# A change to a kernel

A Trainium2 kernel in raw Bass. Each change is traced through the code before it is run; then its result is given, and at the end why.

## The inputs

From the reference program:

~~~python
kernel_name = 'mk_flamingo_gated_d1_seqx_r4_356c52'
~~~

The reference program's inputs, by name, type and shape:

~~~text
x: float32 [32, 128, 512]
ctx_2048: float32 [32, 128, 512]
g_xattn: float32 [1]
g_ffn: float32 [1]
L0_xattn_q_w: float32 [512, 512]
L0_xattn_q_b: float32 [512]
L0_xattn_k_w: float32 [512, 512]
L0_xattn_k_b: float32 [512]
L0_xattn_v_w: float32 [512, 512]
L0_xattn_v_b: float32 [512]
L0_xattn_k_img_w: float32 [512, 512]
L0_xattn_k_img_b: float32 [512]
L0_xattn_v_img_w: float32 [512, 512]
L0_xattn_v_img_b: float32 [512]
L0_xattn_o_w: float32 [512, 512]
L0_xattn_o_b: float32 [512]
L0_xattn_norm_q_w: float32 [512]
L0_xattn_norm_k_w: float32 [512]
L0_xattn_norm_k_img_w: float32 [512]
L0_ffn_W_fc: float32 [2048, 512]
L0_ffn_W_proj: float32 [512, 2048]
~~~

## The kernel

This version passes the check below. Parts that the changes do not touch are left out, as marked.

~~~python
from contextlib import ExitStack
import concourse.bass as bass
from concourse import mybir
F32 = mybir.dt.float32
F16 = mybir.dt.float16
BF16 = mybir.dt.bfloat16
ALU = mybir.AluOpType
ACT = mybir.ActivationFunctionType
AX = mybir.AxisListType
RMAX = bass.bass_isa.ReduceOp.max
P = 128
LN_EPS = 1e-5
QK_EPS = 1e-6
FFN_EPS = 2.0 ** -23
TINY = 1e-30
GROUP = 64
TERNARY_CLIP = 1.001171767711639404296875e-08
X_SCALE = 2.0 ** 10
W_MAX = 2.0 ** 10
C_MAX = 2.0 ** 14
QK_SCALE = 2.0 ** 10
V_SCALE = 2.0 ** -18
LOG_P_SCALE = 9.70406052783923
R_MAX = 181.0
def gated_cross_attention_kernel(nc, x, ctx_t, gains, wq_t, wk_t, wv_t, wo_t, q_b, k_b, o_b, norm_q, norm_k, v_b,
                                 w_fc_t, w_proj_t, out):
    NT = x.shape[0]
    D = x.shape[2]
    C = D // P
    HID = w_fc_t.shape[2]
    M = HID // P
    HD = 32
    H = D // HD
    J = 4
    NG = NT // J
    R = 2 * P
    UP = 4
    LAG = 4
    NU = HID * D // (P * 512)
    TERN = 8
    TD = 5
    TABS = 6
    TAHEAD = 4
    assert C == 4 and M == 4 * UP and H == 16 and NT % J == 0 and J * TERN == 2 * NU
    stack = ExitStack()
    with stack:
        def sb(name, shape, dt=F32):
            return stack.enter_context(nc.sbuf_tensor(name, shape, dt))
        def sem(name):
            return stack.enter_context(nc.semaphore(name))
        def sems(name, n):
            return [sem(f"{name}{i}") for i in range(n)]
        banks = [stack.enter_context(nc.psum_tensor(f"bank{i}", [P, 512], F32)) for i in range(8)]
# ... lines 54 to 154 left out
        big = sb("big", [P, 4 * C * 512])
        stage = [big[:, s * 2048:(s + 1) * 2048] for s in range(4)]
        ht_hi, ht_lo = ([big[:, o + 4096 * i:o + 4096 * i + 2048].bitcast(F16) for i in range(2)] for o in (0, 2048))
        before_out = [out_sb[i // 2][:, i % 2 * 256:(i % 2 + 1) * 256].bitcast(BF16) for i in range(4)]
        abs_w = [sb(f"abs_w{i}", [P, 512], BF16)[:, :] for i in range(TABS - 2)] + before_out[0:2]
        t_scale = [sb(f"t_scale{i}", [P, 512], BF16)[:, :] for i in range(TD - 1)] + before_out[2:3]
        t_mask = [sb(f"t_mask{i}", [P, 512], BF16)[:, :] for i in range(TD - 1)] + before_out[3:4]
        vb_wide = x1[0][:, :].rearrange("p (c k) -> p c k", c=C)
        ob_in = x1[1]
        nk_in = x1[2]
        consts_ready = sem("consts_ready")
        zeros_ready = sem("zeros_ready")
        small_in = sem("small_in")
        stage_in = sems("stage_in", 4)
        w_top_part, w_top_spread, w_top_ready, w_scale_ready, w_hi_ready = (
            sem(n) for n in ("w_top_part", "w_top_spread", "w_top_ready", "w_scale_ready", "w_hi_ready"))
        w_lo_ready = sems("w_lo_ready", 4)
        w_step_ready = sem("w_step_ready")
        gain_ready, vb_ready, wov_done, setup_dve = (sem(n) for n in ("gain_ready", "vb_ready", "wov_done", "setup_dve"))
        abs_ready, sign_ready, gsum_done, tscale_ready, tmax_ready, tmask_ready, tsigned_ready, tern_ready = (
            sem(n) for n in ("abs_ready", "sign_ready", "gsum_done", "tscale_ready", "tmax_ready", "tmask_ready",
                             "tsigned_ready", "tern_ready"))
        fc_top_part, fc_top_spread, fc_top_ready, ffn_consts = (
            sem(n) for n in ("fc_top_part", "fc_top_spread", "fc_top_ready", "ffn_consts"))
        x_in = sems("x_in", 4)
        ctx_in = sems("ctx_in", 2)
        out_free = sems("out_free", 2)
        dve_step = sem("dve_step")
        ln1_ready, ln1_rstd_ready, xn_ready, xt_done, xhi_ready, xlo_ready = (
            sem(n) for n in ("ln1_ready", "ln1_rstd_ready", "xn_ready", "xt_done", "xhi_ready", "xlo_ready"))
        ctx_part_ready, ctx_spread, ctx_top_ready, ctx_step_ready, ctx_scale_ready, chi_ready, clo_ready = (
            sem(n) for n in ("ctx_part_ready", "ctx_spread", "ctx_top_ready", "ctx_step_ready", "ctx_scale_ready",
                             "chi_ready", "clo_ready"))
        q_done, k_done, v_done, o_done = (sem(n) for n in ("q_done", "k_done", "v_done", "o_done"))
        qraw_ready, kraw_ready, qss_ready, kss_ready = (
            sem(n) for n in ("qraw_ready", "kraw_ready", "qss_ready", "kss_ready"))
        qms_ready, qrms_ready, qn_ready, kms_ready, krms_ready, kn_ready = (
            sem(n) for n in ("qms_ready", "qrms_ready", "qn_ready", "kms_ready", "krms_ready", "kn_ready"))
        qt_done, kt_done, qhi_ready, qlo_ready, khi_ready, klo_ready, vhi_ready, vlo_ready = (
            sem(n) for n in ("qt_done", "kt_done", "qhi_ready", "qlo_ready", "khi_ready", "klo_ready", "vhi_ready",
                             "vlo_ready"))
        s_done = sem("s_done")
        top_ready, bias_ready, exp_ready, pt_done, phi_ready, plo_ready, pv_done = (
            sem(n) for n in ("top_ready", "bias_ready", "exp_ready", "pt_done", "phi_ready", "plo_ready", "pv_done"))
        pinv_ready, attn_ready, at_done, ahi_ready, alo_ready = (
            sem(n) for n in ("pinv_ready", "attn_ready", "at_done", "ahi_ready", "alo_ready"))
        xb_ready, x1_ready, ln2_ready, ln2_rstd_ready, x1n_ready, ft_done, fhi_ready, flo_ready = (
            sem(n) for n in ("xb_ready", "x1_ready", "ln2_ready", "ln2_rstd_ready", "x1n_ready", "ft_done", "fhi_ready",
                             "flo_ready"))
        up_done, relu_ready, hhi_ready, h_ready, hlo_ready, hh_ready, hsum_ready = (
            sem(n) for n in ("up_done", "relu_ready", "hhi_ready", "h_ready", "hlo_ready", "hh_ready", "hsum_ready"))
        hms_ready, hrms_ready, hgain_ready = (sem(n) for n in ("hms_ready", "hrms_ready", "hgain_ready"))
        hss_done = sem("hss_done")
        down_done, out_ready = (sem(n) for n in ("down_done", "out_ready"))
        block = stack.enter_context(nc.Block())
        def need(eng, s, n):
            if not isinstance(n, int) or n > 0:
                eng.wait_ge(s, n)
        def held(eng, n):
            if not isinstance(n, int):
                eng.compute_val(n)
            return n
        def piece(t, f):
            return UP * t - 2 * UP + f
        def pairs_before(g, j):
            return 2 * g + j // 2 - 1
        def last_slot(t):
            return isinstance(t, int) and t == NT - 1
        def units(t, place, tern):
            if not tern:
                return ()
            if t < 2:
                here = (place,) if t or place > 1 else () if place == 0 else (0, 1)
            else:
                here = (2 * place, 2 * place + 1) if place < 4 else ()
            return [TERN * t + n for n in here]
        def ternary_place(n):
            if n < NU:
                return w1[:, n // 4, (n % 4) * 512:(n % 4 + 1) * 512]
            return w2[:, n - NU, :]
        def ternary_stage(b):
            return (b, 2) if b < 4 else (2 + b % 2, 3 + (b - 4) // 2)
        @block.sync
        def _(sp):
            def load_tile(t, b):
                need(sp, xb_ready, t - 3)
                sp.dma_start(x_sb[b][:, :], x[bass.ds(t, 1), :, :]).then_inc(x_in[b], 16)
                need(sp, clo_ready, t - 1)
                sp.dma_start(ctx_sb[b % 2][:, :], ctx_t[bass.ds(t, 1), :, :]).then_inc(ctx_in[b % 2], 16)
            def load_ternary(b):
                if b < 4:
                    sp.wait_ge(w_lo_ready[b], 1)
                    if b == 3:
                        sp.wait_ge(wov_done, 1)
                else:
                    sp.wait_ge(sign_ready, 4 * (b - 2) + 4)
                s = ternary_stage(b)[0]
                src = w_fc_t[:, b, :] if b < 4 else w_proj_t[:, (b - 4) * 4:(b - 3) * 4, :]
                sp.dma_start(stage[s], src).then_inc(stage_in[s], 16)
            def store(t, i):
                sp.wait_ge(out_ready, t + 1)
                sp.dma_start(out[bass.ds(t, 1), :, :], out_sb[i % 2][:, :]).then_inc(out_free[i % 2], 16)
            sp.dma_start(x_sb[0][:, :], x[0:1, :, :]).then_inc(x_in[0], 16)
            sp.dma_start(ctx_sb[0][:, :], ctx_t[0:1, :, :]).then_inc(ctx_in[0], 16)
            for s, w in enumerate((wq_t, wk_t, wv_t, wo_t)):
                sp.dma_start(stage[s], w).then_inc(stage_in[s], 16)
                if s == 1:
                    for dst, src in ((gain_in, gains), (qb_sb, q_b), (kb_sb, k_b), (qk_norm, norm_q), (nk_in, norm_k),
                                     (ob_in, o_b), (vb_col, v_b)):
                        sp.dma_start(dst[:, :], src).then_inc(small_in, 16)
                    load_tile(1, 1)
            load_ternary(0)
            load_ternary(1)
            load_tile(2, 2)
            load_ternary(2)
            load_ternary(3)
            load_tile(3, 3)
            load_tile(4, 0)
            load_ternary(4)
            load_ternary(5)
            load_tile(5, 1)
            load_ternary(6)
            load_ternary(7)
            load_tile(6, 2)
            def round_of(g):
                for j in range(J):
                    t = J * g + j
                    if not isinstance(t, int) or t + 3 < NT:
                        load_tile(t + 3, (j + 3) % 4)
                    store(t - LAG, j)
            with sp.Fori(1, NG - 1) as g:
                round_of(g)
            round_of(NG - 1)
            for i in range(LAG):
                store(NT - LAG + i, i)
            for i in range(2):
                sp.wait_ge(out_free[i], 16 * (NT // 2 + 1))
        @block.tensor
        def _(pe):
            def transpose4(dst, src, done):
                for c in range(C):
                    last = nc.tensor.transpose(dst[:, c * P:(c + 1) * P], src[:, c * P:(c + 1) * P], ident[:, :])
                last.then_inc(done, 1)
            def project(dst, hi, lo, w, done):
                for c in range(C):
                    col = slice(c * P, (c + 1) * P)
                    nc.tensor.matmul(dst[:, :], hi[:, col], w_hi[w][:, c, :], start=(c == 0), stop=False)
                    nc.tensor.matmul(dst[:, :], hi[:, col], w_lo[w][:, c, :], start=False, stop=False)
                    last = nc.tensor.matmul(dst[:, :], lo[:, col], w_hi[w][:, c, :], start=False, stop=(c == C - 1))
                last.then_inc(done, 1)
            def spread(dst, column, done):
                nc.tensor.matmul(dst[:, 0:P], column.to_broadcast([P, P]), ident[:, :], start=True,
                                 stop=True).then_inc(done, 1)
            def ffn_up(g, j, f, dst, banks=1):
                t, i, n = J * g + j, (j // 2 + 1) % 2, UP * (j % 2) + f
                if n == 0:
                    pe.wait_ge(flo_ready, t)
                    need(pe, hms_ready, pairs_before(g, j))
                need(pe, relu_ready, piece(t, f) - banks + 1)
                for u in range(2):
                    m = 2 * n + u
                    half = slice(u * R, (u + 1) * R)
                    for c in range(C):
                        w = w1[:, c, m * P:(m + 1) * P]
                        nc.tensor.matmul(dst[:, half], w, ft_hi[i][:, c, :], start=(c == 0), stop=False)
                        last = nc.tensor.matmul(dst[:, half], w, ft_lo[i][:, c, :], start=False, stop=(c == C - 1))
                last.then_inc(up_done, 1)
            def ffn_down(g, j, p, dst, waits=1):
                i, sums = j // 2, j % 2 == 0 and p == (3 if waits == 4 else 1)
                if j % 2 == 0 and (p == 0 or waits == 4):
                    n = 2 * (3 - p) if waits == 4 else 0
                    pe.wait_ge(hlo_ready, piece(J * g + j, 0) - n)
                if sums:
                    pe.wait_ge(hsum_ready, (2 * UP - 1) * pairs_before(g, j))
                    pe.wait_ge(relu_ready, piece(J * g + j, 0))
                for m in range(4 * p, 4 * p + 4):
                    row = slice(m * R + j % 2 * P, m * R + j % 2 * P + P)
                    nc.tensor.matmul(dst[:, :], ht_hi[i][:, row], w2[:, m, :], start=(m == 0), stop=False)
                    last = nc.tensor.matmul(dst[:, :], ht_lo[i][:, row], w2[:, m, :], start=False, stop=(m == M - 1))
                    if p == 3 and m == M - 1:
                        last.then_inc(down_done, 1)
                    if sums:
                        square_sum(m % 4).then_inc(hss_done, 1)
            def square_sum(n):
                i, u = n // 2, n % 2
                return nc.tensor.matmul(up_ps[:, i:i + 1], hh_sum[:, u * R + i * P:u * R + (i + 1) * P], ones_col[:, :],
                                        start=(u == 0), stop=(u == 1))
            def ternary(n):
                pe.wait_ge(abs_ready, n + 1)
                need(pe, tscale_ready, n)
                need(pe, relu_ready, piece(n // TERN, 0))
                nc.tensor.matmul(up_ps[:, :], group_ones[:, :], abs_w[n % TABS], start=True, stop=True).then_inc(gsum_done, 1)
            def normed_rows(t, dst):
                pe.wait_ge(x1n_ready, t + 1)
                transpose4(dst, x1n, ft_done)
            def values_of(t, b):
                pe.wait_ge(plo_ready, 4 * t + b + 1)
                for u in range(4):
                    h = slice((4 * u + b) * HD, (4 * u + b + 1) * HD)
                    q = slice(u * P, (u + 1) * P)
                    nc.tensor.matmul(mix_ps[:, h], pt_hi[b % 2][:, q], v_hi[:, h], start=True, stop=False)
                    nc.tensor.matmul(mix_ps[:, h], pt_hi[b % 2][:, q], v_lo[:, h], start=False, stop=False)
                    last = nc.tensor.matmul(mix_ps[:, h], pt_lo[b % 2][:, q], v_hi[:, h], start=False, stop=True)
                last.then_inc(pv_done, 1)
            def probs_t(t, b):
                pe.wait_ge(exp_ready, 4 * t + b + 1)
                transpose4((tr_a, tr_b)[b % 2], p_sb[b], pt_done)
            def project_out(t):
                if isinstance(t, int) and t == 0:
                    pe.wait_ge(w_lo_ready[3], 1)
                pe.wait_ge(alo_ready, t + 1)
                project(o_ps, at_hi, at_lo, 3, o_done)
            def spread_weight(s, dst):
                pe.wait_ge(w_top_part, s + 1)
                if s == 0:
                    pe.wait_ge(ctx_top_ready, 1)
                else:
                    pe.wait_ge(w_top_ready, s)
                spread(dst, w_top[:, s:s + 1], w_top_spread)
            def constant_row():
                pe.wait_ge(vb_ready, 1)
                pe.wait_ge(stage_in[3], 16)
                for c in range(C):
                    last = nc.tensor.matmul(mix_ps[:, :], vb_wide[:, c, :], stage[3][:, c * D:(c + 1) * D], start=(c == 0),
                                            stop=(c == C - 1))
                last.then_inc(wov_done, 1)
            def slot(g, j, tern, up, down):
                t = J * g + j
                more, first = not last_slot(t), isinstance(t, int) and t == 0
                pe.wait_ge(qn_ready, t + 1)
                if first:
                    pe.wait_ge(xlo_ready, 1)
                else:
                    pe.wait_ge(alo_ready, t)
                transpose4(tr_a, qn, qt_done)
                if not first:
                    project_out(t - 1)
                pe.wait_ge(kn_ready, t + 1)
                if more:
                    pe.wait_ge(ctx_top_ready, t + 2)
                transpose4(tr_b, kn, kt_done)
                if down:
                    ffn_down(g, j, 0, mix_ps)
                if tern and t == 2:
                    pe.wait_ge(fc_top_part, 1)
                    spread(up_ps, fc_top[:, :], fc_top_spread)
                    pe.wait_ge(fc_top_ready, 1)
                for n in units(t, 0, tern):
                    ternary(n)
                if more:
                    pe.wait_ge(xn_ready, t + 2)
                    pe.wait_ge(qlo_ready, t + 1)
                    transpose4(tr_a, xn, xt_done)
                pe.wait_ge(qlo_ready, t + 1)
                pe.wait_ge(klo_ready, t + 1)
                pe.wait_ge(qraw_ready, t + 1)
                pe.wait_ge(kraw_ready, t + 1)
                pe.wait_ge(vlo_ready, t + 1)
                need(pe, x1_ready, t)
                for u in range(4):
                    col = slice(u * P, (u + 1) * P)
                    for n, (q, k) in enumerate(((qt_hi, kt_hi), (qt_hi, kt_lo), (qt_lo, kt_hi))):
                        for b in range(4):
                            row = slice(b * HD, (b + 1) * HD)
                            last = nc.tensor.matmul(score_ps[b][:, col], q[row, col], k[row, col], start=(n == 0),
                                                    stop=(n == 2))
                last.then_inc(s_done, 1)
                if first:
                    spread_weight(3, up_ps)
                    constant_row()
                    pe.wait_ge(w_top_ready, 4)
                if not first:
                    normed_rows(t - 1, tr_b)
                for p in range(1, 4):
                    if down:
                        ffn_down(g, j, p, mix_ps)
                    for n in units(t, p, tern):
                        ternary(n)
                if more:
                    pe.wait_ge(xlo_ready, t + 2)
                probs_t(t, 0)
                for n in units(t, 4, tern):
                    ternary(n)
                if up:
                    if tern:
                        pe.wait_ge(tscale_ready, TERN * t + TERN)
                        pe.wait_ge(tern_ready, NU)
                    ffn_up(g, j, 0, up_ps)
                need(pe, flo_ready, t)
                probs_t(t, 1)
                if more:
                    project(q_ps, xt_hi, xt_lo, 0, q_done)
                if down:
                    pe.wait_ge(out_ready, t - LAG + 1)
                elif first:
                    pe.wait_ge(setup_dve, 1)
                else:
                    pe.wait_ge(attn_ready, t)
                values_of(t, 0)
                probs_t(t, 2)
                values_of(t, 1)
                for n in units(t, 5, tern):
                    ternary(n)
                if up:
                    ffn_up(g, j, 1, up_ps)
                probs_t(t, 3)
                values_of(t, 2)
                if more:
                    pe.wait_ge(clo_ready, t + 2)
                    project(k_ps, ct_hi, ct_lo, 1, k_done)
                values_of(t, 3)
                for n in units(t, 6, tern):
                    ternary(n)
                if up:
                    ffn_up(g, j, 2, up_ps)
                if not (isinstance(t, int) and t + 2 >= NT):
                    pe.wait_ge(ctx_part_ready, t + 3)
                    spread(tr_b, ctx_part[:, :], ctx_spread)
                pe.wait_ge(attn_ready, t + 1)
                transpose4(tr_a, attn, at_done)
                if more:
                    project(v_ps, ct_hi, ct_lo, 2, v_done)
                for n in units(t, 7, tern):
                    ternary(n)
                if up:
                    ffn_up(g, j, 3, up_ps)
            pe.wait_ge(consts_ready, 5)
            pe.wait_ge(ctx_part_ready, 1)
            spread(tr_b, ctx_part[:, :], ctx_spread)
            pe.wait_ge(xn_ready, 1)
            transpose4(tr_a, xn, xt_done)
            spread_weight(0, tr_b)
            spread_weight(1, tr_b)
            pe.wait_ge(w_lo_ready[0], 1)
            pe.wait_ge(xlo_ready, 1)
            project(q_ps, xt_hi, xt_lo, 0, q_done)
            spread_weight(2, tr_b)
            pe.wait_ge(w_lo_ready[1], 1)
            pe.wait_ge(clo_ready, 1)
            project(k_ps, ct_hi, ct_lo, 1, k_done)
            pe.wait_ge(w_top_ready, 3)
            pe.wait_ge(ctx_part_ready, 2)
            spread(tr_b, ctx_part[:, :], ctx_spread)
            pe.wait_ge(w_lo_ready[2], 1)
            project(v_ps, ct_hi, ct_lo, 2, v_done)
            for j in range(J):
                slot(0, j, True, j >= 2, False)
            pe.wait_ge(tern_ready, 2 * NU)
            with pe.Fori(1, NG - 1) as g:
                for j in range(J):
                    slot(g, j, False, True, True)
            for j in range(J):
                slot(NG - 1, j, False, True, True)
            project_out(NT - 1)
            for p in range(4):
                ffn_down(NG, 0, p, mix_ps)
            pe.wait_ge(klo_ready, NT)
            normed_rows(NT - 1, tr_b)
            for p in range(4):
                ffn_down(NG, 1, p, tr_a)
            for j in range(2):
                for f in range(UP):
                    ffn_up(NG, j, f, score_ps[f], 4)
            pe.wait_ge(out_ready, NT - 3)
            for p in range(4):
                ffn_down(NG, 2, p, mix_ps, 4)
            pe.wait_ge(out_ready, NT - 2)
            for p in range(4):
                ffn_down(NG, 3, p, tr_a)
        @block.scalar
        def _(act):
            def copy_hi(dst, src, done, scale=1.0):
                nc.scalar.activation(dst, src, ACT.Copy, scale=scale).then_inc(done, 1)
            def x_hi(t):
                act.wait_ge(xt_done, t + 1)
                need(act, q_done, t)
                copy_hi(xt_hi[:, :], tr_a[:, :], xhi_ready)
            def context_hi(t, par):
                act.wait_ge(ctx_scale_ready, t + 1)
                need(act, v_done, t)
                nc.scalar.activation(ct_hi[:, :], ctx_sb[par][:, :], ACT.Identity,
                                     scale=ctx_scale[:, :]).then_inc(chi_ready, 1)
            def square_sum(t, raw, raw_ready, n, total, done):
                act.wait_ge(raw_ready, t + 1)
                need(act, done, t)
                nc.scalar.activation(square_out[n][:, :], raw[:, :], ACT.Square,
                                     accum_out=total[:, :]).then_inc(done, 1)
            def v_hi_of(t):
                act.wait_ge(v_done, t + 1)
                need(act, pv_done, 4 * t)
                copy_hi(v_hi[:, :], v_ps[:, :], vhi_ready, V_SCALE)
            def relu_hi(g, j, f, src):
                t = J * g + j
                k = piece(t, f)
                n = UP * (j % 2) + f
                act.wait_ge(up_done, k + 1)
                need(act, h_ready, k - 1)
                need(act, hhi_ready, k - 1)
                nc.scalar.activation(relu_sb[f % 2][:, :], src[:, :], ACT.Relu, scale=relu_scale[:, :]).then_inc(relu_ready, 1)
                act.wait_ge(relu_ready, k + 1)
                nc.scalar.activation(ht_hi[(j // 2 + 1) % 2][:, n * 512:(n + 1) * 512], relu_sb[f % 2][:, :],
                                     ACT.Square).then_inc(hhi_ready, 1)
            def squares(g, j, f):
                k, n = piece(J * g + j, f), UP * (j % 2) + f
                act.wait_ge(h_ready, k + 1)
                if n == 0:
                    need(act, hss_done, 4 * pairs_before(g, j))
                    dst = hh_sum
                else:
                    need(act, hsum_ready, (2 * UP - 1) * pairs_before(g, j) + max(0, n - 2))
                    dst = hh_sb[f % 2]
                nc.scalar.activation(dst[:, :], h_sb[f % 2][:, :], ACT.Square).then_inc(hh_ready, 1)
            def ternary(n):
                if n >= 2 * NU:
                    return
                s, loads = ternary_stage(n // 4)
                if n % 4 == 0:
                    act.wait_ge(stage_in[s], 16 * loads)
                src = stage[s][:, (n % 4) * 512:(n % 4 + 1) * 512]
                need(act, gsum_done, n - TABS + 1)
                need(act, tmask_ready, n - TABS + 1)
                nc.scalar.activation(abs_w[n % TABS], src, ACT.Abs, scale=2.0).then_inc(abs_ready, 1)
                nc.scalar.activation(ternary_place(n), src, ACT.Sign).then_inc(sign_ready, 1)
            def normed_hi(t, j):
                act.wait_ge(ft_done, t + 1)
                nc.scalar.activation(ft_hi[j // 2][:, :, j % 2 * P:(j % 2 + 1) * P],
                                     tr_b[:, :].rearrange("p (c t) -> p c t", c=C), ACT.Copy).then_inc(fhi_ready, 1)
# ... lines 582 to 592 left out
            def probs_hi(t, b):
                act.wait_ge(pt_done, 4 * t + b + 1)
                need(act, pv_done, 4 * t + b - 1)
                copy_hi(pt_hi[b % 2][:, :], (tr_a, tr_b)[b % 2][:, :], phi_ready)
            def weight_hi(s):
                act.wait_ge(w_scale_ready, s + 1)
                nc.scalar.activation(w_hi[s][:, :, :].rearrange("p c n -> p (c n)"), stage[s], ACT.Identity,
                                     scale=w_scale[:, s:s + 1]).then_inc(w_hi_ready, 1)
            def slot(g, j, tern, up, down):
# ... lines 602 to 611 left out
                if more and not first:
                    context_hi(t + 1, (j + 1) % 2)
                for n in units(t, 0, tern):
                    ternary(n + TAHEAD)
                if more:
                    x_hi(t + 1)
                if first:
                    context_hi(1, 1)
                exps(t, 0)
                for n in units(t, 1, tern):
                    ternary(n + TAHEAD)
                exps(t, 1)
                if first:
                    weight_hi(3)
                if not first:
                    normed_hi(t - 1, (j - 1) % J)
                for n in units(t, 2, tern):
                    ternary(n + TAHEAD)
                exps(t, 2)
                probs_hi(t, 0)
                exps(t, 3)
                for n in units(t, 3, tern):
                    ternary(n + TAHEAD)
                probs_hi(t, 1)
                if up:
# ... lines 637 to 639 left out
                    squares(g, j, 0)
                for n in units(t, 4, tern):
                    ternary(n + TAHEAD)
                probs_hi(t, 2)
                if more:
# ... lines 645 to 648 left out
                if up:
                    squares(g, j, 1)
                for n in units(t, 5, tern):
                    ternary(n + TAHEAD)
                if more:
                    square_sum(t + 1, k_raw, kraw_ready, 1, k_ss, kss_ready)
                if up:
                    relu_hi(g, j, 2, up_ps)
                for n in units(t, 6, tern):
                    ternary(n + TAHEAD)
                act.wait_ge(at_done, t + 1)
                need(act, o_done, t)
# ... lines 661 to 665 left out
                if up:
                    relu_hi(g, j, 3, up_ps)
                for n in units(t, 7, tern):
                    ternary(n + TAHEAD)
            for s in range(3):
                weight_hi(s)
# ... lines 672 to 679 left out
            for n in range(TAHEAD):
                ternary(n)
            v_hi_of(0)
            for j in range(J):
# ... lines 684 to 698 left out
        def _(dve):
            def sub_lo(dst, src, hi, hi_ready, n, done):
                dve.wait_ge(hi_ready, n)
                nc.vector.tensor_tensor(dst, src, hi, ALU.subtract).then_inc(done, 1)
            def row_stats(src, raw, mv, pair, done, n):
                first = held(dve, 4 * n + 1)
                nc.vector.bn_stats(raw[:, :], src).then_inc(done, 1)
                dve.wait_ge(consts_ready, 5)
                dve.wait_ge(done, first)
                nc.vector.bn_aggr(mv[:, :], raw[:, :]).then_inc(done, 1)
                dve.wait_ge(done, 4 * n + 2)
                nc.vector.tensor_scalar(pair[:, 0:1], mv[:, 0:1], -1.0, None, ALU.mult).then_inc(done, 1)
                nc.vector.tensor_scalar(pair[:, 1:2], mv[:, 1:2], LN_EPS, X_SCALE ** -2, ALU.add,
                                        ALU.mult).then_inc(done, 1)
            def x_stats(t, b, times):
                dve.wait_ge(x_in[b], 16 * times)
                need(dve, xn_ready, t)
                row_stats(x_sb[b][:, :], ln1_raw, ln1_mv, ln1_in, ln1_ready, t)
            def context_max(t, par, times):
                dve.wait_ge(ctx_in[par], 16 * times)
                need(dve, ctx_spread, t)
                nc.vector.tensor_reduce(ctx_part[:, :], ctx_sb[par][:, :], AX.X, ALU.max,
                                        apply_absolute_value=True).then_inc(ctx_part_ready, 1)
            def context_top(t):
                dve.wait_ge(ctx_spread, t + 1)
                need(dve, ctx_step_ready, 3 * t)
                nc.vector.tensor_reduce(ctx_top[:, :], tr_b[:, 0:P], AX.X, ALU.max).then_inc(ctx_top_ready, 1)
            def output_scale(par, top):
                return nc.vector.tensor_scalar(o_unscale[par][:, :], top[:, :], TINY, o_unscale0[:, :], ALU.max, ALU.mult)
            def context_scale(t, par):
                dve.wait_ge(ctx_top_ready, t + 1)
                need(dve, chi_ready, t)
                need(dve, clo_ready, t)
                need(dve, kraw_ready, t)
                need(dve, x1_ready, t - 1)
                nc.vector.tensor_scalar(ctx_step[:, :], ctx_top[:, :], TINY, 1.0 / C_MAX, ALU.max,
                                        ALU.mult).then_inc(ctx_step_ready, 1)
                nc.vector.tensor_scalar(k_unscale[:, :], ctx_top[:, :], TINY, k_unscale0[:, :], ALU.max,
                                        ALU.mult).then_inc(ctx_step_ready, 1)
                if isinstance(t, int) and t == 0:
                    nc.vector.tensor_copy(ctx_top0[:, :], ctx_top[:, :]).then_inc(ctx_step_ready, 1)
                else:
                    output_scale(par, ctx_top).then_inc(ctx_step_ready, 1)
                dve.wait_ge(ctx_step_ready, 3 * t + 3)
                nc.vector.reciprocal(ctx_scale[:, :], ctx_step[:, :]).then_inc(ctx_scale_ready, 1)
            def x_lo(t):
                need(dve, q_done, t)
                sub_lo(xt_lo[:, :], tr_a[:, :], xt_hi[:, :], xhi_ready, t + 1, xlo_ready)
            def context_lo(t, par):
                dve.wait_ge(chi_ready, t + 1)
                dve.wait_ge(ctx_scale_ready, t + 1)
                need(dve, v_done, t)
                nc.vector.scalar_tensor_tensor(out=ct_lo[:, :], in0=ctx_sb[par][:, :], scalar=ctx_scale[:, :],
                                               in1=ct_hi[:, :], op0=ALU.mult, op1=ALU.subtract).then_inc(clo_ready, 1)
            def q_out(t):
                dve.wait_ge(q_done, t + 1)
                need(dve, qn_ready, t)
                nc.vector.scalar_tensor_tensor(out=q_raw[:, :], in0=q_ps[:, :], scalar=q_unscale[:, :], in1=qb_sb[:, :],
                                               op0=ALU.mult, op1=ALU.add).then_inc(qraw_ready, 1)
            def k_out(t):
                dve.wait_ge(k_done, t + 1)
                need(dve, kn_ready, t)
                nc.vector.scalar_tensor_tensor(out=k_raw[:, :], in0=k_ps[:, :], scalar=k_unscale[:, :], in1=kb_sb[:, :],
                                               op0=ALU.mult, op1=ALU.add).then_inc(kraw_ready, 1)
            def k_norm(t):
                dve.wait_ge(krms_ready, t + 1)
                need(dve, kt_done, t)
                nc.vector.scalar_tensor_tensor(out=kn[:, :], in0=k_raw[:, :], scalar=k_rms[:, :], in1=qk_norm[:, :],
                                               op0=ALU.mult, op1=ALU.mult).then_inc(kn_ready, 1)
            def v_lo_of(t):
                dve.wait_ge(vhi_ready, t + 1)
                need(dve, pv_done, 4 * t)
                nc.vector.scalar_tensor_tensor(out=v_lo[:, :], in0=v_ps[:, :], scalar=V_SCALE, in1=v_hi[:, :],
                                               op0=ALU.mult, op1=ALU.subtract).then_inc(vlo_ready, 1)
            def hidden(g, j, f):
                k = piece(J * g + j, f)
                dve.wait_ge(relu_ready, k + 1)
                need(dve, hh_ready, k - 1)
                need(dve, hlo_ready, k - 1)
                nc.vector.tensor_tensor(h_sb[f % 2][:, :], relu_sb[f % 2][:, :], relu_sb[f % 2][:, :],
                                        ALU.mult).then_inc(h_ready, 1)
            def hidden_lo(g, j, f):
                k = piece(J * g + j, f)
                n = UP * (j % 2) + f
                i = (j // 2 + 1) % 2
                dve.wait_ge(h_ready, k + 1)
                sub_lo(ht_lo[i][:, n * 512:(n + 1) * 512], h_sb[f % 2][:, :], ht_hi[i][:, n * 512:(n + 1) * 512], hhi_ready,
                       k + 1, hlo_ready)
            def ffn_out(g, j, src):
                dve.wait_ge(down_done, J * g + j - LAG + 1)
                dve.wait_ge(hgain_ready, pairs_before(g, j))
                dve.wait_ge(out_free[j % 2], 16 * (2 * g - 1 + j // 2))
                nc.vector.scalar_tensor_tensor(out=out_sb[j % 2][:, :], in0=src[:, :], scalar=h_gain[:, j % 2:j % 2 + 1],
                                               in1=x1[j][:, :], op0=ALU.mult, op1=ALU.add).then_inc(out_ready, 1)
            def hidden_mean_square(g, j):
                n = pairs_before(g, j)
                dve.wait_ge(hss_done, 4 * n)
                nc.vector.tensor_scalar(h_ms[:, :], up_ps[:, 0:2], ms_scale[:, :], FFN_EPS, ALU.mult,
                                        ALU.add).then_inc(hms_ready, 1)
            def ternary(n):
                dve.wait_ge(gsum_done, n + 1)
                need(dve, tsigned_ready, n - TD + 1)
                nc.vector.tensor_scalar(t_scale[n % TD], up_ps[:, :], 0.5 / GROUP, TERNARY_CLIP, ALU.mult,
                                        ALU.max).then_inc(tscale_ready, 1)
                dve.wait_ge(tscale_ready, n + 1)
                need(dve, tern_ready, n - TD + 1)
                nc.vector.tensor_tensor(t_mask[n % TD], abs_w[n % TABS], t_scale[n % TD], ALU.is_gt).then_inc(tmask_ready, 1)
                if n < NU:
                    need(dve, tmax_ready, n)
                    nc.vector.tensor_tensor(scale_top[:, :], scale_top[:, :], t_scale[n % TD], ALU.max).then_inc(tmax_ready, 1)
            def normed_lo(t, j):
                dve.wait_ge(fhi_ready, t + 1)
                col = slice(j % 2 * P, (j % 2 + 1) * P)
                nc.vector.tensor_tensor(ft_lo[j // 2][:, :, col], tr_b[:, :].rearrange("p (c t) -> p c t", c=C),
                                        ft_hi[j // 2][:, :, col], ALU.subtract).then_inc(flo_ready, 1)
            def score_top(t, b):
                if b == 0:
                    dve.wait_ge(s_done, t + 1)
                    need(dve, exp_ready, 4 * t)
                nc.vector.tensor_reduce(s_top[:, b:H:4], score_ps[b][:, :].rearrange("p (u k) -> p u k", k=P), AX.X,
                                        ALU.max).then_inc(top_ready, 1)
                dve.wait_ge(top_ready, 4 * t + b + 1)
                nc.vector.tensor_scalar(exp_bias[:, b:H:4], s_top[:, b:H:4], neg_exp_scale[:, :], LOG_P_SCALE, ALU.mult,
                                        ALU.add).then_inc(bias_ready, 1)
            def probs_lo(t, b):
                need(dve, pv_done, 4 * t + b - 1)
                sub_lo(pt_lo[b % 2][:, :], (tr_a, tr_b)[b % 2][:, :], pt_hi[b % 2][:, :], phi_ready, 4 * t + b + 1, plo_ready)
            def x1_out(t, j):
                dve.wait_ge(o_done, t + 1)
                dve.wait_ge(xb_ready, t + 1)
                nc.vector.scalar_tensor_tensor(out=x1[j][:, :], in0=o_ps[:, :], scalar=o_unscale[j % 2][:, :], in1=xb[:, :],
                                               op0=ALU.mult, op1=ALU.add).then_inc(x1_ready, 1)
            def x1_stats(t, j):
                dve.wait_ge(x1_ready, t + 1)
                need(dve, x1n_ready, t)
                row_stats(x1[j][:, :], ln2_raw, ln2_mv, ln2_in, ln2_ready, t)
            def attention(t):
                dve.wait_ge(pv_done, 4 * t + 4)
                dve.wait_ge(pinv_ready, t + 1)
                need(dve, at_done, t)
                nc.vector.tensor_tensor(attn[:, :].rearrange("p (h d) -> p h d", d=HD),
                                        mix_ps[:, :].rearrange("p (h d) -> p h d", d=HD),
                                        p_inv[:, :].unsqueeze(2).to_broadcast([P, H, HD]), ALU.mult).then_inc(attn_ready, 1)
            step = [0]
            def chain(ins):
                step[0] += 1
                ins.then_inc(dve_step, 1)
                dve.wait_ge(dve_step, step[0])
            def weight_max(s):
                dve.wait_ge(stage_in[s], 16)
                nc.vector.tensor_reduce(w_top[:, s:s + 1], stage[s], AX.X, ALU.max,
                                        apply_absolute_value=True).then_inc(w_top_part, 1)
            def weight_scale(s, spread):
                dve.wait_ge(w_top_spread, s + 1)
                nc.vector.tensor_reduce(w_top_all[:, s:s + 1], spread[:, 0:P], AX.X, ALU.max).then_inc(w_top_ready, 1)
                dve.wait_ge(w_top_ready, s + 1)
                nc.vector.tensor_scalar(w_step[:, s:s + 1], w_top_all[:, s:s + 1], TINY, 1.0 / W_MAX, ALU.max,
                                        ALU.mult).then_inc(w_step_ready, 1)
                dve.wait_ge(w_step_ready, s + 1)
                nc.vector.reciprocal(w_scale[:, s:s + 1], w_step[:, s:s + 1]).then_inc(w_scale_ready, 1)
            def weight_lo(s):
                dve.wait_ge(w_scale_ready, s + 1)
                dve.wait_ge(w_hi_ready, s + 1)
                nc.vector.scalar_tensor_tensor(out=w_lo[s][:, :, :].rearrange("p c n -> p (c n)"), in0=stage[s],
                                               scalar=w_scale[:, s:s + 1],
                                               in1=w_hi[s][:, :, :].rearrange("p c n -> p (c n)"), op0=ALU.mult,
                                               op1=ALU.subtract).then_inc(w_lo_ready[s], 1)
            def output_constants():
                weight_scale(3, up_ps)
                dve.wait_ge(gain_ready, 1)
                chain(nc.vector.tensor_tensor(tmp_c[:, 0:1], w_step[:, 2:3], w_step[:, 3:4], ALU.mult))
                chain(nc.vector.tensor_scalar(o_unscale0[:, :], tmp_c[:, 0:1], gain[:, 0:1], 1.0 / (V_SCALE * C_MAX), ALU.mult,
                                              ALU.mult))
                chain(output_scale(0, ctx_top0))
            def constant_row():
                dve.wait_ge(wov_done, 1)
                chain(nc.vector.tensor_tensor(o_const[:, :], mix_ps[:, :], ob_in[:, :], ALU.add))
                chain(nc.vector.tensor_scalar(o_const[:, :], o_const[:, :], gain[:, 0:1], None, ALU.mult))
                nc.vector.memset(tmp_c[:, 2:3], 0.0).then_inc(setup_dve, 1)
            def next_stats(t, g, j):
                x_stats(t, j % 4, g + 1 + j // J)
                context_max(t, j % 2, 2 * g + 1 + j // 2)
            def ffn_scales():
                dve.wait_ge(fc_top_spread, 1)
                nc.vector.tensor_reduce(fc_top_all[:, :], up_ps[:, 0:P], AX.X, ALU.max).then_inc(fc_top_ready, 1)
                dve.wait_ge(fc_top_ready, 1)
                chain(nc.vector.tensor_scalar(tmp_c[:, 1:2], fc_top_all[:, :], D * X_SCALE / R_MAX, None, ALU.mult))
                chain(nc.vector.reciprocal(relu_scale[:, :], tmp_c[:, 1:2]))
                chain(nc.vector.tensor_scalar(tmp_c[:, 1:2], fc_top_all[:, :], D / R_MAX, None, ALU.mult))
                chain(nc.vector.tensor_tensor(h_unscale[:, :], tmp_c[:, 1:2], tmp_c[:, 1:2], ALU.mult))
                chain(nc.vector.tensor_tensor(tmp_c[:, 0:1], h_unscale[:, :], h_unscale[:, :], ALU.mult))
                chain(nc.vector.tensor_scalar(ms_scale[:, :], tmp_c[:, 0:1], 1.0 / HID, None, ALU.mult))
                nc.vector.tensor_tensor(out_gain[:, :], h_unscale[:, :], gain[:, 1:2], ALU.mult).then_inc(ffn_consts, 1)
            def slot(g, j, tern, up, down):
                t = J * g + j
                more, first = not last_slot(t), isinstance(t, int) and t == 0
                started = isinstance(t, int) and t == 2
                two_more = not (isinstance(t, int) and t + 2 >= NT)
                need(dve, s_done, t)
                sub_lo(qt_lo[:, :], tr_a[:, :], qt_hi[:, :], qhi_ready, t + 1, qlo_ready)
                if up and not started:
                    hidden_lo(g, j - 1, 3)
                if not first:
                    x1_out(t - 1, (j - 1) % J)
                sub_lo(kt_lo[:, :], tr_b[:, :], kt_hi[:, :], khi_ready, t + 1, klo_ready)
                if first:
                    weight_max(3)
                    x_lo(1)
                    output_constants()
                if more:
                    context_scale(t + 1, (j + 1) % 2)
                if started:
                    ffn_scales()
                if not first:
                    x1_stats(t - 1, (j - 1) % J)
                for n in units(t, 0, tern):
                    ternary(n)
                if more:
                    if not first:
                        context_lo(t + 1, (j + 1) % 2)
                        x_lo(t + 1)
                for b in range(4):
                    score_top(t, b)
                    for n in units(t, b, tern and b > 0):
                        ternary(n)
                if first:
                    context_lo(1, 1)
                    weight_lo(3)
                    constant_row()
                if down and j % 2 == 0:
                    hidden_mean_square(g, j)
                if two_more and not tern:
                    next_stats(t + 2, g, j + 2)
                if not first:
                    normed_lo(t - 1, (j - 1) % J)
                if down:
                    ffn_out(g, j, mix_ps)
                probs_lo(t, 0)
                if two_more and tern:
                    next_stats(t + 2, g, j + 2)
                for n in units(t, 4, tern):
                    ternary(n)
                probs_lo(t, 1)
                if up:
                    hidden(g, j, 0)
                    hidden_lo(g, j, 0)
                if more:
                    q_out(t + 1)
                probs_lo(t, 2)
                for n in units(t, 5, tern):
                    ternary(n)
                if up:
                    hidden(g, j, 1)
                probs_lo(t, 3)
                if up:
                    hidden_lo(g, j, 1)
                dve.wait_ge(exp_ready, 4 * t + 4)
                need(dve, attn_ready, t)
                nc.vector.reciprocal(p_inv[:, :], p_sum[:, :]).then_inc(pinv_ready, 1)
                if more:
                    k_out(t + 1)
                attention(t)
                if more:
                    k_norm(t + 1)
                for n in units(t, 6, tern):
                    ternary(n)
                if up:
                    hidden(g, j, 2)
                    hidden_lo(g, j, 2)
                if two_more:
                    context_top(t + 2)
                need(dve, o_done, t)
                sub_lo(at_lo[:, :], tr_a[:, :], at_hi[:, :], ahi_ready, t + 1, alo_ready)
                if more:
                    v_lo_of(t + 1)
                for n in units(t, 7, tern):
                    ternary(n)
                if up:
                    hidden(g, j, 3)
                if isinstance(t, int) and t == 1:
                    dve.wait_ge(tmax_ready, NU)
                    nc.vector.tensor_reduce(fc_top[:, :], scale_top[:, :], AX.X, ALU.max).then_inc(fc_top_part, 1)
            nc.vector.memset(ones_col[:, :], 1.0).then_inc(consts_ready, 1)
            nc.vector.memset(minus_half[:, :], -0.5).then_inc(consts_ready, 1)
            chain(nc.vector.memset(scale_top[:, :], 0.0))
            chain(nc.vector.memset(group_ones[:, :], 0.0))
            for r in range(0, P, GROUP):
                nc.vector.memset(group_ones[r:r + GROUP, r:r + GROUP], 1.0).then_inc(consts_ready, 1)
            for i in range(2):
                nc.vector.memset(tmp_c[:, i:i + 1], 0.0).then_inc(out_free[i], 16)
            dve.wait_ge(consts_ready, 5)
# ... lines 990 to 1047 left out
        def _(pool):
# ... lines 1049 to 1058 left out
            def rms(t, ss, ss_ready, ms, ms_ready, scale, out_rms, done, used):
                count, before = held(pool, t + 1), held(pool, t)
                pool.wait_ge(consts_ready, 5)
                pool.wait_ge(ss_ready, count)
                need(pool, used, before)
                nc.gpsimd.tensor_scalar(ms[:, :], ss[:, :], scale ** -2 / D, QK_EPS * scale ** -2, ALU.mult,
                                        ALU.add).then_inc(ms_ready, 1)
                pool.wait_ge(ms_ready, count)
                nc.gpsimd.tensor_tensor(out_rms[:, :], ms[:, :], minus_half[:, 0:1], ALU.pow).then_inc(done, 1)
            def x_norm(t, b):
                need(pool, xt_done, t)
                norm_rows(t, x_sb[b][:, :], ln1_in, ln1_ready, ln1_rstd, ln1_rstd_ready, xn[:, :], xn_ready)
            def q_norm(t):
                rms(t, q_ss, qss_ready, q_ms, qms_ready, QK_SCALE, q_rms, qrms_ready, qn_ready)
                count, before = held(pool, t + 1), held(pool, t)
                pool.wait_ge(consts_ready, 5)
                pool.wait_ge(qrms_ready, count)
                need(pool, qt_done, before)
                nc.gpsimd.tensor_scalar(qn[:, :], q_raw[:, :], q_rms[:, :], 1.0, ALU.mult, ALU.mult).then_inc(qn_ready, 1)
            def k_rms_of(t):
                rms(t, k_ss, kss_ready, k_ms, kms_ready, 1.0, k_rms, krms_ready, kn_ready)
            def hidden_sum(g, j, f):
                n = UP * (j % 2) + f
                if n == 0:
                    return
                pool.wait_ge(hh_ready, piece(J * g + j, f) + 1)
                need(pool, hsum_ready, (2 * UP - 1) * pairs_before(g, j) + n - 1)
                nc.gpsimd.tensor_tensor(hh_sum[:, :], hh_sum[:, :], hh_sb[f % 2][:, :], ALU.add).then_inc(hsum_ready, 1)
            def hidden_gain(g, j):
                n = held(pool, pairs_before(g, j))
                t = J * g + j
                pool.wait_ge(hms_ready, n)
                nc.gpsimd.tensor_tensor(h_rms[:, :], h_ms[:, :], minus_half[:, :], ALU.pow).then_inc(hrms_ready, 1)
                pool.wait_ge(consts_ready, 5)
                pool.wait_ge(hrms_ready, n)
                nc.gpsimd.tensor_scalar(h_gain[:, :], h_rms[:, :], out_gain[:, :], 1.0, ALU.mult,
                                        ALU.mult).then_inc(hgain_ready, 1)
            def ternary(n):
                pool.wait_ge(sign_ready, n + 1)
                pool.wait_ge(tscale_ready, n + 1)
                nc.gpsimd.tensor_tensor(ternary_place(n), ternary_place(n), t_scale[n % TD], ALU.mult).then_inc(tsigned_ready, 1)
                pool.wait_ge(tsigned_ready, n + 1)
                pool.wait_ge(tmask_ready, n + 1)
                nc.gpsimd.tensor_tensor(ternary_place(n), ternary_place(n), t_mask[n % TD], ALU.mult).then_inc(tern_ready, 1)
            def x1_norm(t, j):
                need(pool, ft_done, t)
                norm_rows(t, x1[j][:, :], ln2_in, ln2_ready, ln2_rstd, ln2_rstd_ready, x1n[:, :], x1n_ready)
            def rows_plus_constant(t, j):
                need(pool, x1_ready, t)
                nc.gpsimd.tensor_tensor(xb[:, :], x_sb[j][:, :], o_const[:, :], ALU.add).then_inc(xb_ready, 1)
            def slot(g, j, tern, up, down):
# ... lines 1110 to 1116 left out
                if not first:
                    rows_plus_constant(t, j)
                for n in units(t, 0, tern):
                    ternary(n)
                if down and j % 2 == 0:
                    hidden_gain(g, j)
                for p in range(1, 4):
                    for n in units(t, p, tern):
                        ternary(n)
                if first:
                    pool.wait_ge(setup_dve, 1)
# ... lines 1128 to 1130 left out
                for p in range(4, 6):
                    for n in units(t, p, tern):
                        ternary(n)
                if up:
                    hidden_sum(g, j, 0)
# ... lines 1136 to 1139 left out
                if more:
                    k_rms_of(t + 1)
                for n in units(t, 6, tern):
                    ternary(n)
                if up:
                    hidden_sum(g, j, 2)
                for n in units(t, 7, tern):
                    ternary(n)
            nc.gpsimd.memset(ident[:, :], 0.0).then_inc(zeros_ready, 1)
            pool.wait_ge(zeros_ready, 1)
# ... lines 1150 to 1169 left out
def kernel(x, ctx_2048, g_xattn, g_ffn, L0_xattn_q_w, L0_xattn_q_b, L0_xattn_k_w, L0_xattn_k_b, L0_xattn_v_w,
# ... lines 1171 to 1175 left out
    def chunks(w_t):
        return np.ascontiguousarray(w_t.reshape(-1, P, w_t.shape[1]).transpose(1, 0, 2))
    def rows(v):
        return np.ascontiguousarray(np.broadcast_to(np.asarray(v).reshape(1, -1), (P, np.asarray(v).size)))
# ... lines 1180 to 1195 left out
    args = {n: nc.dram_tensor(f"in_{n}", a.shape, mybir.dt.from_np(a.dtype), kind="ExternalInput").ap()
            for n, a in ins.items()}
    out = nc.dram_tensor("out", x.shape, F32, kind="ExternalOutput").ap()
# ... lines 1199 to 1202 left out
~~~

## The check

Each version is built for the chip and then run in the instruction-level simulator with its race detector on. The run must end, and the outputs must be finite and agree with the reference within bounds. A version can fail by a data race, a semaphore race, a deadlock, NaN or inf, wrong values, a read of memory that it has not written, or a refusal by the build. The simulator fills memory that was never written with NaN and refuses most reads of bytes that still belong to an earlier tile.

## Change 1, to the kernel above

~~~diff
--- before.py
+++ after.py
@@ -226,7 +226,7 @@
             if t < 2:
                 here = (place,) if t or place > 1 else () if place == 0 else (0, 1)
             else:
-                here = (2 * place, 2 * place + 1) if place < 4 else ()
+                here = ((0,), (1, 2), (3, 4), (5, 6), (), (), (), (7,))[place]
             return [TERN * t + n for n in here]
         def ternary_place(n):
             if n < NU:
@@ -342,7 +342,7 @@
             def ternary(n):
                 pe.wait_ge(abs_ready, n + 1)
                 need(pe, tscale_ready, n)
-                need(pe, relu_ready, piece(n // TERN, 0))
+                need(pe, relu_ready, piece(n // TERN, 3 if n % TERN == 7 else 0))
                 nc.tensor.matmul(up_ps[:, :], group_ones[:, :], abs_w[n % TABS], start=True, stop=True).then_inc(gsum_done, 1)
             def normed_rows(t, dst):
                 pe.wait_ge(x1n_ready, t + 1)
@@ -437,7 +437,7 @@
                     ternary(n)
                 if up:
                     if tern:
-                        pe.wait_ge(tscale_ready, TERN * t + TERN)
+                        pe.wait_ge(tscale_ready, TERN * t + TERN - 1)
                         pe.wait_ge(tern_ready, NU)
                     ffn_up(g, j, 0, up_ps)
                 need(pe, flo_ready, t)
@@ -477,6 +477,8 @@
                 for n in units(t, 7, tern):
                     ternary(n)
                 if up:
+                    if tern:
+                        pe.wait_ge(tscale_ready, TERN * t + TERN)
                     ffn_up(g, j, 3, up_ps)
             pe.wait_ge(consts_ready, 5)
             pe.wait_ge(ctx_part_ready, 1)
@@ -901,6 +903,8 @@
                 if not first:
                     x1_out(t - 1, (j - 1) % J)
                 sub_lo(kt_lo[:, :], tr_b[:, :], kt_hi[:, :], khi_ready, t + 1, klo_ready)
+                for n in units(t, 0, tern):
+                    ternary(n)
                 if first:
                     weight_max(3)
                     x_lo(1)
@@ -911,8 +915,6 @@
                     ffn_scales()
                 if not first:
                     x1_stats(t - 1, (j - 1) % J)
-                for n in units(t, 0, tern):
-                    ternary(n)
                 if more:
                     if not first:
                         context_lo(t + 1, (j + 1) % 2)
~~~

### Trace

1. The diff, hunk by hunk.
 - `units`: for t >= 2, places 0 to 7 now yield (0,), (1,2), (3,4), (5,6), (), (), (), (7,). All four compute engines use it.
 - PE `ternary`: for n % 8 == 7 the wait on `relu_ready` becomes `piece(n // TERN, 3)`. This guards bank `up_ps`.
 - PE before `ffn_up(g, j, 0, up_ps)`: the `tscale_ready` wait drops to 8t+7.
 - PE before `ffn_up(g, j, 3, up_ps)`: a new wait for 8t+8 in ternary slots.
 - DVE `slot`: the place-0 `ternary(n)` loop moves from after `x1_stats` to right after the `klo_ready` subtract. It now precedes `weight_max(3)`, `output_constants`, `context_scale`, `ffn_scales` and `x1_stats`.

2. Unit lists. For t=0, place 0 gives (), place 1 gives (0,1), and places 2 to 7 give one each, so n=0..7. For t=1, n=8..15, one per place. For t=2: 16 | 17,18 | 19,20 | 21,22 | none | none | none | 23. For t=3: 24 | 25,26 | 27,28 | 29,30 | then 31 at place 7. Order stays ascending and each n appears once, so the counts n+1 on `gsum_done`, `abs_ready` and `tscale_ready` still match.

3. Does unit 23 overwrite `up_ps` while it is in use? `piece(2, 3)` = 8-8+3 = 3. `relu_ready` reaches 3 when `relu_hi` for f=2 has read `up_ps`, and PE issues that `ffn_up` at place 6, before place 7. For n=31, `piece(3, 3)` = 7, met in the same way. For n=7 and n=15 the values are -5 and -1, and `need` skips them. DVE reads the sums for `t_scale`, and `pe.wait_ge(tscale_ready, TERN * t + TERN)` then holds `ffn_up` f=3. At f=0, 8*2+7 = 23 covers units up to 22. The bank's users are ordered here.

4. Does the ACT lead starve PE? ACT produces n+4. Unit 23 on PE needs `abs_ready` 24, made at ACT's loop item n=19 (place 2 of t=2). ACT's item 22 makes 26, waiting for `gsum_done` 21 and `tmask_ready` 21, which units up to 20 supply. Item 23 makes 27, needing 22. No inversion appears there.

5. The moved DVE loop at t=0: `units(0, 0, True)` is empty, so nothing moves ahead of `weight_max(3)`.

6. At t=1 DVE reaches `ternary(8)` and waits `gsum_done` 9. On PE, before that matmul come `qn_ready` 2, `alo_ready` 1, `project_out(0)`, `kn_ready` 2 and `ctx_top_ready` 3. DVE supplies `alo_ready`, `kn_ready` and `ctx_top_ready` in slot 0 (`context_top(2)`, third increment). `abs_ready` 9 comes from ACT item n=4 in slot 0. `context_scale(2)` is later on DVE, but PE does not need it before unit 8. This trip gets through.

7. At t=2, `started` is true. What does PE do before unit 16? The printed order is:
 `pe.wait_ge(fc_top_part, 1)`
 `spread(up_ps, fc_top[:, :], fc_top_spread)`
 `pe.wait_ge(fc_top_ready, 1)`
 then `for n in units(t, 0, tern): ternary(n)`, that is n=16.
 `fc_top_part` is raised by DVE at the end of slot 1, so the spread can run. `fc_top_ready` has one increment, inside DVE's `ffn_scales()`.

8. What does DVE do at t=2? After `qt_lo`, `x1_out(1, 1)` and `kt_lo` comes the moved loop: `ternary(16)`, whose first line is `dve.wait_ge(gsum_done, n + 1)`, a wait for 17. Slots 0 and 1 gave 16 increments. The seventeenth belongs to PE's unit 16, behind `fc_top_ready`. `ffn_scales()` follows on DVE only after `context_scale(3)`, later than this wait. Thus DVE waits for PE's unit 16, and PE waits for DVE's `ffn_scales`.

9. Could anything else release it? `gsum_done` is incremented only in PE `ternary`, and `fc_top_ready` only in `ffn_scales`, called once under `if started`. Both engines run their own stream in program order, and neither wait can be passed. Before the change `ffn_scales()` stood ahead of the loop, which broke the cycle. The left-out lines of ACT and Pool `slot` hold neither block: the DVE and PE bodies are printed whole.

10. Do earlier trips offer another failure? Slots 0 and 1 keep their unit lists and PE waits. DVE's earlier unit 8 uses `t_scale[3]`, `t_mask[3]` and `abs_w[2]` under unchanged `tsigned_ready`, `tern_ready` and `abs_ready` ordering. Nothing fails there.

11. Weighing: the bank sharing in step 3 and the ACT lead in step 4 hold, but the moved loop closes a two-engine cycle at t=2 on every schedule: DVE on `gsum_done` >= 17, PE on `fc_top_ready` >= 1. The forecast is a deadlock in the third slot, before any output is stored.

Verdict before the run: it deadlocks (chance of passing: 2 in 100).

### Result

The version deadlocked.

~~~text
DeadlockException: Deadlock detected!
simulate(): machine quiescent with 5 timeline(s) still parked — deadlock:
  Core 0: DVE waits for PE, PE waits for DVE.
  The program has branches, so an instruction said to be still to come may never run.
  Core 0: DVE is stuck at I-6127 (EventSemaphore, just before kernel.py:803): gsum_done (Sem123) is 16 and must be >= 17. PE I-758 (Matmult, kernel.py:346) would add 1, but comes 1 instruction after I-757, where PE is stuck; 15 more instructions would add to it.
  Core 0: PE is stuck at I-757 (EventSemaphore, just before kernel.py:346): fc_top_ready (Sem131) is 0 and must be >= 1. DVE I-6143 (TensorReduce, kernel.py:885) would add 1, but comes 10 instructions after I-6127, where DVE is stuck.
  Core 0: ACT is stuck at I-4433 (EventSemaphore, just before kernel.py:537): ctx_scale_ready (Sem152) is 3 and must be >= 4. DVE I-6141 (Reciprocal, kernel.py:745) would add 1, but comes 9 instructions after I-6127, where DVE is stuck; 8 more instructions would add to it.
  Core 0: SP is stuck at I-93 (DMACopy, kernel.py:243): clo_ready (Sem154) is 3 and must be >= 4. DVE I-6170 (TensorScalarPtr, kernel.py:753) would add 1, but comes 25 instructions after I-6127, where DVE is stuck; 8 more instructions would add to it.
  Core 0: PL is stuck at I-7944 (EventSemaphore, just before kernel.py:1057): ln2_ready (Sem192) is 4 and must be >= 8. DVE I-6160 (BNStats, kernel.py:707) would add 1, but comes 19 instructions after I-6127, where DVE is stuck; 43 more instructions would add to it.
~~~

## Trying a fix

Steps 7 and 8 found this cycle. DVE I-6127 is `ternary(16)`, with gsum_done at 16 of 17; PE I-757 awaits fc_top_ready, 0 of 1, whose increment is DVE I-6143 in `ffn_scales()`. That call must precede the moved loop.

~~~diff
--- before.py
+++ after.py
@@ -904,4 +904,6 @@
                     x1_out(t - 1, (j - 1) % J)
                 sub_lo(kt_lo[:, :], tr_b[:, :], kt_hi[:, :], khi_ready, t + 1, klo_ready)
+                if started:
+                    ffn_scales()
                 for n in units(t, 0, tern):
                     ternary(n)
@@ -912,6 +914,4 @@
                 if more:
                     context_scale(t + 1, (j + 1) % 2)
-                if started:
-                    ffn_scales()
                 if not first:
                     x1_stats(t - 1, (j - 1) % J)
~~~

PE needs only slot 1 results before the `fc_top` spread, so `ffn_scales()` can finish and raise `fc_top_ready` ahead of unit 16. Its inputs are ready and the `dve_step` chain stays in program order. The later units, 23 and 31 included, keep their guards on `up_ps`. The remaining risk is a second cycle in slots 2 or 3 through left-out ACT or Pool lines; the printed counts show none. Chance of passing: 88 in 100.

The patched version passed the check.

The run confirms that the cycle is gone and that no second fault shows in the simulator; the patched version was not run on a chip. The patch cures the fault and keeps the early loop, though on DVE unit 16 still follows the scale chain, as it did before the change. The cause's "That call must precede the moved loop" is too wide: only the `fc_top_all` reduce, which raises `fc_top_ready`, has to; the chain after it could stay at its later place.

## Why change 1 failed

Each engine executes its stream in order, so two engines block for good when each waits for an increment that stands behind the other's wait. The rule comes from the code and the message. The kernel as first given called `ffn_scales()` before the place-0 loop on DVE, which protected these lines. A chip would hang too: the debugging page of the Trainium skill lists an unsatisfiable set of semaphore waits as a cause of kernel hangs.

The trace in hindsight. The forecast of a deadlock was right, and steps 7 and 8 decided it. The failing run reached t=2, which settles step 6's claim that unit 8 gets through at t=1. The bank order of step 3 for units 23 and 31, and the ACT lead of step 4 at those units, were not reached in that run; the patched version keeps those lines, and its pass supports them. The calls of `slot` on DVE and of `q_norm` on Pool, which steps 6 and 8 take for granted, stand in left-out lines; the counts in the message bear them out.

To carry over. When a loop containing a cross-engine wait is moved earlier on one engine, list every increment it now precedes there, including one-time setup under conditions such as `started`, and check whether the engine that must meet the wait is held by one of them, directly or through another engine.
